# Attention, gated experts, second attention and ternary feed-forward over sixteen batches

A Trainium2 kernel in raw Bass, and a series of changes to it. Each change is traced through the code, then its result is given.

The kernel runs five phases in turn: `context`, `attention` for layer 0, `experts`, `attention` for layer 1 and `ternary_ffn`, over B = 16 batches of 128 rows. Inside a phase each engine has its own instruction stream, and counting semaphores order the streams. In `attention`, `run` pipelines the batches: PE makes scores, shifted scores and products in PSUM, ACT takes exponentials and copies banks to SBUF, DVE takes maxima, splits them and normalises, Pool fills `v_aug` and clears the rows of the maxima, and SP loads rows into four slots. The class `Queries` prepares layer 1's queries per group of four batches: statistics, `root`, normalise, turn, project, copy, `leave`, `split`, and a store to `q_dram`. Groups 0 to 2 are prepared in `experts`, with group 2's store left to the second attention, and group 3 (`last`) inside the second attention.

## The inputs

The reference program's inputs, by name, type and shape:

~~~text
x: float32 [16, 128, 128]
ctx_1024: float32 [16, 128, 128]
mask_BxS2_if1: int32 [16, 128]
L0_xattn_Wq: float32 [128, 128]
L0_xattn_bq: float32 [128]
L0_xattn_Wk: float32 [128, 128]
L0_xattn_bk: float32 [128]
L0_xattn_Wv: float32 [128, 128]
L0_xattn_bv: float32 [128]
L0_xattn_Wo: float32 [128, 128]
L0_xattn_bo: float32 [128]
L0_ffn_norm_weight: float32 [128]
L0_ffn_gate_w: float32 [8, 128]
L0_ffn_w1: float32 [8, 256, 128]
L0_ffn_b1: float32 [8, 256]
L0_ffn_w2: float32 [8, 128, 256]
L0_ffn_b2: float32 [8, 128]
L1_xattn_Wq: float32 [128, 128]
L1_xattn_Wk: float32 [128, 128]
L1_xattn_Wv: float32 [128, 128]
L1_xattn_Wo: float32 [128, 128]
L1_ffn_w_gate: float32 [512, 128]
L1_ffn_w_up: float32 [512, 128]
L1_ffn_w_down: float32 [128, 512]
~~~

## The kernel

This version passes the check below. Parts that the changes do not touch are left out, as marked.

~~~python
from contextlib import ExitStack
import concourse.bass as bass
from concourse import mybir
ALU = mybir.AluOpType
ACT = mybir.ActivationFunctionType
AX_X = mybir.AxisListType.X
F32 = mybir.dt.float32
BF16 = mybir.dt.bfloat16
I32 = mybir.dt.int32
U32 = mybir.dt.uint32
P = 128
B = 16
T = B * P
D = 128
H = 16
DK = D // H
HQ = 4
NQ = H // HQ
G = 4
NG = B // G
GT = G * P
E = 8
HID = 256
M = HID // P
F = 512
FK = F // P
EPS_LN = 1e-5
EPS_RMS = 1e-6
SCALE = 1.0 / DK ** 0.5
MASKED = -1e30
MAGIC = 1.5 * 2.0 ** 23
PARTS = 3
PRODUCTS = PARTS * PARTS * DK
ROW_MAX = 96
ROW_MASK = ROW_MAX + PARTS
K_PARTS = 5
SLOTS = 4
STAT_STEPS = 7
def wait(eng, sem, value):
    if isinstance(value, int) and value <= 0:
        return
    eng.wait_ge(sem, value)
def exists(b):
    return not isinstance(b, int) or 0 <= b < B
def of_slot(b, r, slots, each):
    return (b - r) * (each // slots) + each
def batch_of(x_all, b):
    return x_all[:, bass.ds(b, 1), :].rearrange("p b d -> p (b d)")
# ... lines 49 to 54 left out
    def settle(self):
        wait(self.eng, self.sem, self.base + self.n)
# ... lines 57 to 88 left out
UNITS = [("k", 0), ("k", 1), ("q", 0), ("k", 2), ("q", 1), ("k", 3), ("q", 2), ("q", 3)]
EARLY = 5
def store_unit(sp, c, n, sem):
    kind, g = UNITS[n]
    store_parts(sp, c[kind + "_dram"][0], g * G, c["parts"][:, n], K_PARTS if kind == "k" else PARTS, sem)
class Queries:
    def __init__(self, nc, ctx, c):
        def sb(name, shape, dt):
            return ctx.enter_context(nc.sbuf_tensor("q1_" + name, shape, dt))
        def sem(name):
            return ctx.enter_context(nc.semaphore("q1_" + name))
        self.c = c
        self.full, self.rest = sb("full", [P, GT], F32), sb("rest", [P, GT], F32)
        self.xn, self.xn_t = sb("xn", [P, G, D], F32), sb("xn_t", [P, GT], F32)
        self.st, self.mean, self.tmp = sb("st", [P, G, 6], F32), sb("mean", [P, G], F32), sb("tmp", [P, G], F32)
        self.vareps, self.rstd = sb("vareps", [P, G], F32), sb("rstd", [P, G], F32)
        self.st_ready, self.stats_step, self.xn_ready, self.turned, self.xt_ready = (
            sem("st_ready"), sem("stats_step"), sem("xn_ready"), sem("turned"), sem("xt_ready"))
        self.done, self.copied, self.rest_ready, self.split_step = (
            sem("done"), sem("copied"), sem("rest_ready"), sem("split_step"))
        self.stored = [sem(f"stored{n}") for n in range(3)]
    def parts(self, g):
        return self.c["parts"][:, bass.ds(NG + g, 1)].rearrange("p g r s -> p (g r) s")
    def stats(self, dve, g):
        for j in range(G):
            dve.bn_stats(self.st[:, j, :], batch_of(self.c["x"], g * G + j)).then_inc(self.st_ready, 1)
    def variance(self, dve, g):
        wait(dve, self.st_ready, (g + 1) * G)
        mean_and_variance(dve, self.stats_step, g * (STAT_STEPS + 1), self.st, self.mean[:], self.vareps[:], self.tmp[:])
    def root(self, pool, g):
        wait(pool, self.stats_step, g * (STAT_STEPS + 1) + STAT_STEPS)
        pool.tensor_tensor(self.rstd[:], self.vareps[:], self.c["half"][:, 0:G], ALU.pow).then_inc(self.stats_step, 1)
    def normalise(self, dve, g):
        wait(dve, self.stats_step, (g + 1) * (STAT_STEPS + 1))
        for j in range(G):
            dve.tensor_scalar(self.xn[:, j, :], batch_of(self.c["x"], g * G + j), self.mean[:, j:j + 1],
                              self.rstd[:, j:j + 1], ALU.subtract, ALU.mult).then_inc(self.xn_ready, 1)
    def turn(self, pe, g, bank):
        wait(pe, self.xn_ready, (g + 1) * G)
        for j in range(G):
            last = pe.transpose(bank[:, j * P:(j + 1) * P], self.xn[:, j, :], self.c["ident"][:])
        last.then_inc(self.turned, 1)
    def copy_turned(self, act, g, bank):
        wait(act, self.turned, g + 1)
        act.activation(self.xn_t[:], bank, ACT.Copy).then_inc(self.xt_ready, 1)
    def project(self, pe, g, bank):
        wait(pe, self.xt_ready, g + 1)
        pe.matmul(bank, self.c["attn_w"][:, 1, 0, :], self.xn_t[:], start=True, stop=True).then_inc(self.done, 1)
    def copy(self, act, g, bank):
        wait(act, self.done, g + 1)
        act.activation(self.parts(g)[:, 0, :], bank, ACT.Copy).then_inc(self.copied, 1)
        act.activation(self.full[:], bank, ACT.Copy).then_inc(self.copied, 1)
    def leave(self, pool, g):
        wait(pool, self.copied, 2 * (g + 1))
        pool.tensor_tensor(self.rest[:], self.full[:], self.parts(g)[:, 0, :], ALU.subtract).then_inc(self.rest_ready, 1)
    def split(self, dve, g):
        wait(dve, self.rest_ready, g + 1)
        dve.tensor_copy(self.parts(g)[:, 1, :], self.rest[:]).then_inc(self.split_step, 1)
        wait(dve, self.split_step, 2 * g + 1)
        dve.tensor_tensor(self.parts(g)[:, 2, :], self.rest[:], self.parts(g)[:, 1, :], ALU.subtract)\
           .then_inc(self.split_step, 1)
    def store(self, sp, g, signal):
        wait(sp, self.split_step, 2 * (g + 1))
        store_parts(sp, self.c["q_dram"][1], g * G, self.parts(g), PARTS, signal)
class Tokens:
    STEPS = STAT_STEPS + 3
    def __init__(self, nc, ctx, c):
        def sb(name, shape):
            return ctx.enter_context(nc.sbuf_tensor("tok_" + name, shape, F32))
# ... lines 158 to 160 left out
        self.stats_step, self.tk_ready, self.scale_ready = (
            ctx.enter_context(nc.semaphore("tok_" + n)) for n in ("stats_step", "tk_ready", "scale_ready"))
    def variance(self, dve, g, stages=(0, 1, 2)):
        cols = bass.ds(g * G, G)
        mean_and_variance(dve, self.stats_step, g * self.STEPS, self.c["st"][:, cols, :],
                          self.c["mean"][:, cols], self.c["vareps"][:, cols], self.tmp[:, cols], stages)
    def square(self, dve, g, stages=(0, 1)):
        cols, vareps = bass.ds(g * G, G), self.c["vareps"]
        for stage in stages:
            dve.wait_ge(self.stats_step, g * self.STEPS + STAT_STEPS + stage)
            if stage == 0:
                dve.tensor_scalar(self.tmp[:, cols], vareps[:, cols], -EPS_LN, None, ALU.add).then_inc(self.stats_step, 1)
            else:
                dve.scalar_tensor_tensor(out=vareps[:, bass.ds(g * G + B, G)], in0=vareps[:, cols], scalar=EPS_RMS,
                                         in1=self.tmp[:, cols], op0=ALU.mult, op1=ALU.add).then_inc(self.stats_step, 1)
    def root(self, pool, g):
        def both(tile):
            return tile[:].rearrange("p (n b) -> p n b", n=2)[:, :, bass.ds(g * G, G)]
        wait(pool, self.stats_step, g * self.STEPS + STAT_STEPS + 2)
        pool.tensor_tensor(both(self.c["rstd"]), both(self.c["vareps"]), self.c["half"][:, 0:2 * G]
                           .rearrange("p (n b) -> p n b", n=2), ALU.pow).then_inc(self.stats_step, 1)
    def normalise(self, dve, g, batches=range(G)):
        wait(dve, self.stats_step, (g + 1) * self.STEPS)
        for j in batches:
            b = g * G + j
            dve.tensor_scalar(batch_of(self.tk, b), batch_of(self.c["x"], b), self.c["mean"][:, bass.ds(b, 1)],
                              self.c["rstd"][:, bass.ds(b + B, 1)], ALU.subtract, ALU.mult).then_inc(self.tk_ready, 1)
    def scales(self, dve):
        dve.tensor_scalar(self.x_scl[:], self.c["rstd"][:, 0:B], 1.0, None, ALU.add).then_inc(self.scale_ready, 1)
        dve.scalar_tensor_tensor(out=self.x_off[:], in0=self.c["mean"][:], scalar=-1.0,
                                 in1=self.c["rstd"][:, 0:B], op0=ALU.mult, op1=ALU.mult).then_inc(self.scale_ready, 1)
    def piece(self, dve, g, n):
        if n < 3:
            self.variance(dve, g, (n,))
# ... lines 195 to 200 left out
class Inputs:
    STEPS = 5
    def __init__(self, nc, ctx, c):
        def sb(name, shape):
            return ctx.enter_context(nc.sbuf_tensor("in_" + name, shape, F32))
# ... lines 206 to 209 left out
        self.stats_step, self.xh_ready, self.scale_step = (
            ctx.enter_context(nc.semaphore("in_" + n)) for n in ("stats_step", "xh_ready", "scale_step"))
    def of_group(self, tile, g):
        return tile[:, bass.ds(g * G, G)]
    def variance(self, dve, g, stages=(0, 1, 2)):
        mean_and_variance(dve, self.stats_step, g * (STAT_STEPS + 1), self.c["st"][:, bass.ds(g * G, G), :],
                          *(self.of_group(tile, g) for tile in (self.c["mean"], self.c["vareps"], self.tmp)), stages)
    def root(self, pool, g):
        wait(pool, self.stats_step, g * (STAT_STEPS + 1) + STAT_STEPS)
        pool.tensor_tensor(self.of_group(self.c["rstd"], g), self.of_group(self.c["vareps"], g), self.c["half"][:, 0:G],
                           ALU.pow).then_inc(self.stats_step, 1)
    def normalise(self, dve, g, batches=range(G)):
        wait(dve, self.stats_step, (g + 1) * (STAT_STEPS + 1))
        for j in batches:
            b = g * G + j
            dve.tensor_scalar(batch_of(self.xh, b), batch_of(self.c["x"], b), self.c["mean"][:, bass.ds(b, 1)],
                              self.c["rstd"][:, bass.ds(b, 1)], ALU.subtract, ALU.mult).then_inc(self.xh_ready, 1)
    def scales(self, dve, g, stages=(0, 1, 2)):
# ... lines 228 to 230 left out
        for stage in stages:
# ... lines 232 to 239 left out
            else:
# ... lines 241 to 244 left out
                assert ch.n == self.STEPS
    def piece(self, dve, g, n):
        if n < 3:
            self.variance(dve, g, (n,))
        elif n in (5, 6):
            self.normalise(dve, g, ((0, 1), (2, 3))[n - 5])
        elif n in (7, 8, 9):
            self.scales(dve, g, (n - 7,))
def main_kernel(nc, t):
    with ExitStack() as ctx:
        def sb(name, shape, dt):
            return ctx.enter_context(nc.sbuf_tensor(name, shape, dt))
        c = {
# ... lines 258 to 276 left out
            "weights_in": ctx.enter_context(nc.semaphore("weights_in")),
            "late_stored": ctx.enter_context(nc.semaphore("late_stored")),
            "parts": sb("parts", [P, 2 * NG, PARTS, GT], BF16),
            "parts_stored": ctx.enter_context(nc.semaphore("parts_stored")),
            "rows_in": [[ctx.enter_context(nc.semaphore(f"rows_in{layer}_{r}")) for r in range(SLOTS)]
                        for layer in range(2)],
            "k_dram": nc.dram_tensor("k_dram", (2, B, K_PARTS, P, P), BF16).ap(),
            "q_dram": nc.dram_tensor("q_dram", (2, B, PARTS, P, P), BF16).ap(),
            "mask_dram": nc.dram_tensor("mask_dram", (B, P), BF16).ap(),
# ... lines 286 to 293 left out
def context(nc, t, c):
    x_all, ident, identb, upper = c["x"], c["ident"], c["identb"], c["upper"]
    attn_w, k_rows, q_rows, ctx_t, mean, rstd = (c["attn_w"], c["k_rows"], c["q_rows"], c["ctx_t"], c["mean"], c["rstd"])
    with ExitStack() as ph:
        def sb(name, shape, dt):
            return ph.enter_context(nc.sbuf_tensor(name, shape, dt))
        def sem(name):
            return ph.enter_context(nc.semaphore(name))
        N = len(UNITS)
# ... lines 303 to 309 left out
        ps_p = ph.enter_context(nc.psum_tensor("ps_p", [P, 2, GT], F32))
        ps_x = ph.enter_context(nc.psum_tensor("ps_x", [P, 2, GT], F32))
        ps_v = ph.enter_context(nc.psum_tensor("ps_v", [P, 2, GT], F32))
# ... lines 313 to 363 left out
        def _(pool):
            pool.memset(ident[:], 0.0).then_inc(made, 1)
            pool.memset(identb[:], 0.0).then_inc(made, 1)
            pool.memset(upper[:], 0.0).then_inc(made, 1)
            pool.memset(c["lower"][:], 0.0).then_inc(made, 1)
            pool.memset(c["half"][:], -0.5).then_inc(consts, 1)
            pool.memset(c["ones"][:], 1.0).then_inc(consts, 1)
            pool.memset(c["zero"][:], 0).then_inc(consts, 1)
            pool.wait_ge(made, 4)
            for tile in (ident, identb):
                pool.affine_select(out=tile[:], in_=tile[:], compare_op=ALU.not_equal, fill=1.0, base=0,
                                   pattern=[[-1, P]], channel_multiplier=1).then_inc(consts, 1)
            pool.affine_select(out=upper[:], in_=upper[:], compare_op=ALU.is_ge, fill=MASKED, base=0,
                               pattern=[[-1, P]], channel_multiplier=1).then_inc(consts, 1)
            pool.affine_select(out=c["lower"][:], in_=c["lower"][:], compare_op=ALU.is_ge, fill=MASKED, base=0,
                               pattern=[[1, P]], channel_multiplier=-1).then_inc(consts, 1)
            pool.memset(one_rows[:], 1.0).then_inc(ones_ready, 1)
            pool.memset(q_rows[:, 0:2].rearrange("p s h t -> p (s h t)").bitcast(U32), 0).then_inc(rows_clear, 1)
            pool.wait_ge(consts, 7)
            for n in range(N):
                for g in {1: (0, 1), 2: (2, 3)}.get(n, ()):
                    pool.wait_ge(stats_step, STAT_STEPS)
                    cols = slice(g * G, (g + 1) * G)
                    pool.tensor_tensor(rstd[:, cols], c["vareps"][:, cols], c["half"][:, cols], ALU.pow)\
                        .then_inc(stats_step, 1)
                pool.wait_ge(copied, 2 * (n + 1))
                pool.tensor_tensor(rest[:, n], full[:, n], parts[:, n, 0], ALU.subtract).then_inc(rest_ready, 1)
        @block.vector
        def _(dve):
# ... lines 393 to 399 left out
            def values(g):
                dve.wait_ge(v_done, g + 1)
                dve.wait_ge(row_in, 32)
                dve.tensor_tensor(c["v"][:, 0, g * G:(g + 1) * G, :], ps_v[:, g % 2, :].rearrange("p (b d) -> p b d", b=G),
                                  c["row_bias"][:, 0, :].unsqueeze(1).to_broadcast([P, G, D]), ALU.add)\
                   .then_inc(v_ready, 1)
            def normalise(g):
                dve.wait_ge(stats_step, STAT_STEPS + g + 1)
                for b in range(g * G, (g + 1) * G):
                    dve.tensor_scalar(xn[:, b, :], x_all[:, b, :], mean[:, b:b + 1], rstd[:, b:b + 1],
                                      ALU.subtract, ALU.mult).then_inc(xn_ready, 1)
            def split(n):
                dve.wait_ge(rest_ready, n + 1)
                dve.tensor_copy(parts[:, n, 1], rest[:, n]).then_inc(split_step, 1)
                dve.wait_ge(split_step, 2 * n + 1)
                dve.tensor_tensor(parts[:, n, 2], rest[:, n], parts[:, n, 1], ALU.subtract).then_inc(split_step, 1)
# ... lines 416 to 434 left out
        def _(pe):
            def turn(g):
                pe.wait_ge(xn_ready, (g + 1) * G)
                wait(pe, xt_ready, g - 1)
                for j in range(G):
                    last = pe.transpose(ps_x[:, g % 2, j * P:(j + 1) * P], xn[:, g * G + j, :], ident[:])
                last.then_inc(t_done, 1)
# ... lines 442 to 447 left out
            for n, (kind, g) in enumerate(UNITS):
                wait(pe, copied, 2 * (n - 1))
                if kind == "k":
                    if g == 0:
# ... lines 452 to 469 left out
        def _(act):
            act.wait_ge(bias_in, 32)
            def copy_turned(g):
                act.wait_ge(t_done, g + 1)
                act.activation(xn_t[:, g, :], ps_x[:, g % 2, :], ACT.Copy).then_inc(xt_ready, 1)
            for n, (kind, g) in enumerate(UNITS):
                if kind == "q":
                    if g == 0:
                        copy_turned(0)
                    if g + 1 < NG:
                        copy_turned(g + 1)
                act.wait_ge(p_done, n + 1)
                bias = c["attn_bias"][:, 1:2] if kind == "k" else c["attn_bias"][:, 0:1]
                act.activation(parts[:, n, 0], ps_p[:, n % 2, :], ACT.Identity, bias=bias).then_inc(copied, 1)
                act.activation(full[:, n], ps_p[:, n % 2, :], ACT.Identity, bias=bias).then_inc(copied, 1)
def attention(nc, t, c, layer):
    x_all, ident, identb, attn_w = c["x"], c["ident"], c["identb"], c["attn_w"]
    k_rows, q_rows, rows_in = c["k_rows"], c["q_rows"], c["rows_in"][layer]
    with ExitStack() as ph:
        def sb(name, shape, dt):
            return ph.enter_context(nc.sbuf_tensor(f"{name}{layer}", shape, dt))
        def psum(name, shape, dt):
            return ph.enter_context(nc.psum_tensor(f"{name}{layer}", shape, dt))
        def sem(name):
            return ph.enter_context(nc.semaphore(f"{name}{layer}"))
        W = HQ * P
        VW = 32
# ... lines 497 to 520 left out
        st_ready, cleared, row_clear = sem("st_ready"), sem("cleared"), sem("row_clear")
        n_loads = 2 if layer == 0 else 3
        block = ph.enter_context(nc.Block())
        queries, last = c["q1"], NG - 1
        also = layer == 1
        inputs = c["tokens"] if layer == 0 else c["inputs"]
        def run(eng, step, after, beside=None):
            for b in range(-3, 2 + SLOTS):
                if b > -3:
                    step(b, b % SLOTS)
                if b in after:
                    after[b]()
            with eng.Fori(1, (B - 4) // SLOTS) as i:
                for j in range(SLOTS):
                    if beside:
                        beside(j, i - 1)
                    step(i * SLOTS + (2 + j), (2 + j) % SLOTS)
            for b in range(B - 2, B + 2):
                if beside:
                    beside(b - (B - 2), NG - 2)
                step(b, b % SLOTS)
        @block.sync
        def _(sp):
# ... lines 544 to 546 left out
            def load(b, r):
                sp.wait_ge(shifted, (b - SLOTS + 1) * NQ)
                load_rows(sp, c, layer, b, r)
                lay_maxima(b - 2, (r - 2) % SLOTS)
            if layer == 1:
                queries.store(sp, last - 1, queries.stored[2])
            lay_maxima(0, 0)
            lay_maxima(1, 1)
            if layer == 0:
                sp.wait_ge(c["parts_stored"], 16 * (2 * K_PARTS + PARTS))
            else:
                sp.wait_ge(queries.stored[1], 16 * PARTS)
            for b in range(SLOTS, 2 * SLOTS):
                load(b, b % SLOTS)
                if layer == 0 and b - SLOTS < len(UNITS) - EARLY:
                    store_unit(sp, c, EARLY + b - SLOTS, c["late_stored"])
                if layer == 1 and b == SLOTS:
                    queries.store(sp, last, queries.stored[2])
            if layer == 0:
                sp.wait_ge(c["late_stored"], 16 * (K_PARTS + 2 * PARTS))
            else:
                sp.wait_ge(queries.stored[2], 16 * PARTS * 2)
            with sp.Fori(2, B // SLOTS) as i:
                for r in range(SLOTS):
                    load(i * SLOTS + r, r)
            for b in range(B - 2, B):
                lay_maxima(b, b % SLOTS)
            if layer == 0:
                for key in ("gate_w", "norm_w", "b1", "b2", "w1", "w2"):
                    sp.dma_start(c[key][:], t[key]).then_inc(c["weights_in"] if key in ("w1", "w2") else gate_in, 16)
                for n, key in enumerate(("w_gate", "w_up")):
                    sp.dma_start(c["ffn_w"][:, n, :], t[key]).then_inc(c["weights_in"], 16)
# ... lines 579 to 582 left out
        def _(pe):
            def scores(b, q, r):
                n = b * NQ + q
                if q == 0:
                    wait(pe, rows_in[r], of_slot(b, r, SLOTS, 16 * n_loads))
                    wait(pe, row_clear, b - SLOTS + 1)
                wait(pe, max_done, n - 1)
                if layer == 1:
# ... lines 591 to 619 left out
                last.then_inc(pv_done, 1)
            def turn_maxima(b, s):
                wait(pe, neg_ready, b + 1)
                wait(pe, negt_ready, b)
                pe.transpose(ps_n[:, 0:P], neg_parts[:, s, :], identb[:]).then_inc(negt_done, 1)
            def turn_back(b, s):
                wait(pe, ot_ready, b + 1)
                wait(pe, o_step, 2 * b)
                for q in range(NQ):
                    last = pe.transpose(ps_o[:, q * P:(q + 1) * P], o_t[:, s, q * P:(q + 1) * P], ident[:])
                last.then_inc(ot_back, 1)
            def turn_output(b, s):
                wait(pe, o_step, 2 * b + 2)
                wait(pe, x_ready, b)
                pe.transpose(ps_y[:, 0:P], o[:, s, :], ident[:]).then_inc(oot_done, 1)
            def project(b, s):
                wait(pe, oot_ready, b + 1)
                pe.matmul(ps_y[:, P:2 * P], oo_t[:, s, :], attn_w[:, layer, 3, :], start=True, stop=True)\
                  .then_inc(y_done, 1)
            def step(b, r):
                s = r % 2
                for q in range(NQ):
                    if exists(b + 2):
                        scores(b + 2, q, (r + 2) % SLOTS)
                    if q == 0 and exists(b - 1):
                        values(b - 1, NQ - 1, 1 - s)
                    if exists(b):
                        shifted_scores(b, q, r)
                    if q == 1 and exists(b - 2):
                        turn_output(b - 2, s)
                    if q > 0 and exists(b):
                        values(b, q - 1, s)
                    if q == 1 and exists(b + 1):
                        turn_maxima(b + 1, 1 - s)
                    if q == 2 and exists(b - 2):
                        project(b - 2, s)
                    if q == 2 and exists(b - 1):
                        turn_back(b - 1, 1 - s)
            run(pe, step, {-2: lambda: queries.turn(pe, last, ps_o[:]),
                           -1: lambda: queries.project(pe, last, ps_o[:]),
                           0: lambda: pe.wait_ge(queries.copied, 2 * NG)} if also else {})
        @block.vector
        def _(dve):
            dve.wait_ge(cleared, 1)
            def maxima(b, q, s):
                n = b * NQ + q
                wait(dve, scored, n + 1)
                dve.tensor_reduce(neg[:, s, q * HQ:(q + 1) * HQ], ps_s[:, q % 2, :].rearrange("p (h k) -> p h k", h=HQ),
                                  AX_X, ALU.max, negate=True).then_inc(max_done, 1)
            def split(b, s):
                ch = Chain(dve, neg_step, b * 3)
                wait(dve, max_done, (b + 1) * NQ)
                ch.step(dve.tensor_copy(neg_parts[:, s, 0:H], neg[:, s, :]))
                ch.settle()
                ch.step(dve.tensor_tensor(neg_rest[:, s, :], neg[:, s, :], neg_parts[:, s, 0:H], ALU.subtract))
                ch.settle()
                ch.step(dve.tensor_copy(neg_parts[:, s, H:2 * H], neg_rest[:, s, :]))
                ch.settle()
                dve.tensor_tensor(neg_parts[:, s, 2 * H:3 * H], neg_rest[:, s, :], neg_parts[:, s, H:2 * H],
                                  ALU.subtract).then_inc(neg_ready, 1)
            def normalise_output(b, s):
                wait(dve, ot_back, b + 1)
                heads = ps_o[:].rearrange("p (h c) -> p h c", h=H)
                dve.reciprocal(inv[:, s, :], heads[:, :, DK]).then_inc(o_step, 1)
                wait(dve, o_step, 2 * b + 1)
                dve.tensor_tensor(o[:, s, :].rearrange("p (h d) -> p h d", h=H), heads[:, :, 0:DK],
                                  inv[:, s, :].unsqueeze(2).to_broadcast([P, H, DK]), ALU.mult).then_inc(o_step, 1)
            def residual(b):
                wait(dve, y_done, b + 1)
                dve.tensor_tensor(batch_of(x_all, b), ps_y[:, P:2 * P], batch_of(x_all, b), ALU.add).then_inc(x_ready, 1)
            def stats(b):
                dve.bn_stats(batch_of(c["st"], b), batch_of(x_all, b)).then_inc(st_ready, 1)
            piece = []
            def step(b, r):
                s = r % 2
                for q in range(NQ):
                    if q == 3 and exists(b - 2):
                        residual(b - 2)
                        wait(dve, x_ready, b - 1)
                    if q == 3 and piece and layer == 0:
                        piece[0](1)
                    if exists(b + 2):
                        maxima(b + 2, q, s)
                    if q == 3 and exists(b - 2):
                        stats(b - 2)
                    if q == 3 and exists(b - 1):
                        normalise_output(b - 1, 1 - s)
                    if q == 2 and piece and layer == 0:
                        piece[0](0)
                    if q < 3 and piece and layer == 1:
                        piece[0](q)
                piece.clear()
                if exists(b + 2):
                    split(b + 2, s)
            def normalise_queries():
                queries.stats(dve, last)
                queries.variance(dve, last)
                queries.normalise(dve, last)
            def beside(j, g):
                if j == 0:
                    wait(dve, st_ready, (g + 1) * G)
                piece[:] = [lambda q: inputs.piece(dve, g, (2 if layer == 0 else 3) * j + q)]
            run(dve, step, {-3: normalise_queries,
                            0: lambda: queries.split(dve, last)} if also else {1: lambda: dve.wait_ge(bias_added, 1)},
                beside)
        @block.scalar
        def _(act):
            def exponentials(b, q):
                n = b * NQ + q
                wait(act, shifted, n + 1)
                wait(act, pv_done, n - NQ + 1)
                act.activation(probs[:, q, :], ps_e[:, q % 2, :], ACT.Exp, scale=SCALE).then_inc(exp_done, 1)
            def copy_sums(b, s):
                wait(act, pv_done, (b + 1) * NQ)
                act.activation(o_t[:, s, :], ps_v[:], ACT.Copy).then_inc(ot_ready, 1)
            def copy_maxima(b, r):
                s = r % 2
                wait(act, negt_done, b + 1)
                wait(act, neg_laid[(r - 2) % SLOTS], of_slot(b - 2, (r - 2) % SLOTS, SLOTS, 16))
                act.activation(neg_t[:, s, :], ps_n[0:PARTS * H, 0:P], ACT.Copy).then_inc(negt_ready, 1)
            def copy_output(b, s):
                wait(act, oot_done, b + 1)
                act.activation(oo_t[:, s, :], ps_y[:, 0:P], ACT.Copy).then_inc(oot_ready, 1)
            def step(b, r):
                s = r % 2
                for q in range(NQ):
                    if q == 0 and exists(b - 1):
                        copy_sums(b - 1, 1 - s)
                    if exists(b):
                        exponentials(b, q)
                    if q == 1 and exists(b - 2):
                        copy_output(b - 2, s)
                    if q == 1 and exists(b + 1):
                        copy_maxima(b + 1, (r + 1) % SLOTS)
            run(act, step, {-2: lambda: queries.copy_turned(act, last, ps_o[:]),
                            -1: lambda: queries.copy(act, last, ps_o[:])} if also else {})
        @block.gpsimd
        def _(pool):
            pool.memset(neg_parts[:], 0.0).then_inc(cleared, 1)
            if also:
                queries.root(pool, last)
            pool.memset(v_aug[:], 0.0).then_inc(cleared, 1)
            pool.wait_ge(cleared, 2)
            pool.memset(v_aug[:, :, :, DK:DK + 1], 1.0).then_inc(cleared, 1)
            pool.wait_ge(cleared, 3)
            def fill(b, s):
                wait(pool, pv_done, (b - 1) * NQ)
                wait(pool, row_clear, b - 2)
                pool.tensor_copy(v_aug[:, s, :, 0:DK],
                                 c["v"][:, layer, bass.ds(b, 1), :].rearrange("p b (h d) -> p (b h) d", h=H))\
                    .then_inc(vaug_ready, 1)
            def clear_maxima(b, r):
                wait(pool, vaug_ready, b + 3 if exists(b + 2) else B)
                zeros = c["zero"][ROW_MAX:ROW_MASK, 0:1].to_broadcast([PARTS, H * P // 2])
                pool.tensor_tensor(q_rows[ROW_MAX:ROW_MASK, r].rearrange("p h t -> p (h t)").bitcast(I32), zeros, zeros,
                                   ALU.add).then_inc(row_clear, 1)
            def step(b, r):
                if exists(b + 1):
                    fill(b + 1, 1 - r % 2)
                if exists(b - 1) and exists(b + 1):
                    clear_maxima(b - 1, (r - 1) % SLOTS)
            def add_bias():
                pool.wait_ge(row_clear, 1)
                pool.tensor_tensor(x_all[:], x_all[:], c["row_bias"][:, 1, :].unsqueeze(1).to_broadcast([P, B, D]),
                                   ALU.add).then_inc(bias_added, 1)
                pool.wait_ge(bias_added, 1)
            def beside(j, g):
                if j == (2 if layer == 0 else 1):
                    wait(pool, row_clear, B - 2 if isinstance(g, int) else (g + 1) * G + 1 + j)
                    inputs.root(pool, g)
                    wait(pool, inputs.stats_step, (g + 1) * (Tokens.STEPS if layer == 0 else STAT_STEPS + 1))
            run(pool, step, {0: lambda: queries.leave(pool, last)} if also else {1: add_bias}, beside)
def experts(nc, t, c):
    x_all, ident, mean, rstd, vareps = c["x"], c["ident"], c["mean"], c["rstd"], c["vareps"]
    attn_w, ctx_t, w1, w2, ffn_w = c["attn_w"], c["ctx_t"], c["w1"], c["w2"], c["ffn_w"]
    gate_w, norm_w, b1, b2 = c["gate_w"], c["norm_w"], c["b1"], c["b2"]
    with ExitStack() as ph:
        def sb(name, shape, dt):
            return ph.enter_context(nc.sbuf_tensor(name, shape, dt))
        def sem(name):
            return ph.enter_context(nc.semaphore(name))
        wtmp = sb("wtmp", [P, 3, F], F32)
        wsum, winv = sb("wsum", [P, 3], F32), sb("winv", [P, 3], F32)
        tok_t = sb("tok_t", [P, T], F32)
# ... lines 804 to 814 left out
        ps_h = ph.enter_context(nc.psum_tensor("ps_h", [P, 2, GT], F32))
        ps_y = ph.enter_context(nc.psum_tensor("ps_ym", [P, 2, GT], F32))
        ps_c = ph.enter_context(nc.psum_tensor("ps_c", [P, GT], F32))
        ps_b = ph.enter_context(nc.psum_tensor("ps_b", [P, GT], F32))
        ps_g = ph.enter_context(nc.psum_tensor("ps_g", [P, GT], F32))
        ps_q = ph.enter_context(nc.psum_tensor("ps_q", [P, GT], F32))
# ... lines 821 to 827 left out
        cg_ready, ct_done, ct_ready, b_done, b_read = (
            sem("cg_ready"), sem("ct_done"), sem("ct_ready"), sem("b_done"), sem("b_read"))
        queries = c["q1"]
        block = ph.enter_context(nc.Block())
        lent = (ps_q, ps_c)
        @block.sync
        def _(sp):
            for g in range(NG):
                sp.wait_ge(k_split, 2 * (g + 1))
                store_parts(sp, c["k_dram"][1], g * G, k_parts[:, g], K_PARTS, k_stored)
            queries.store(sp, 0, queries.stored[0])
            sp.wait_ge(k_stored, 16 * K_PARTS * NG)
            sp.wait_ge(queries.stored[0], 16 * PARTS)
            for b in range(SLOTS):
                load_rows(sp, c, 1, b, b)
            queries.store(sp, 1, queries.stored[1])
        @block.gpsimd
        def _(pool):
            pool.iota(rank_i[:], pattern=[[-1, E]], base=E, channel_multiplier=0).then_inc(rank_ready, 1)
            pool.wait_ge(rank_ready, 1)
            pool.tensor_copy(rank[:], rank_i[:]).then_inc(rank_ready, 1)
            tokens.root(pool, NG - 1)
            for g in range(NG):
                pool.wait_ge(k_copied, 2 * (g + 1))
                pool.tensor_tensor(k_rest[:, g], k_full[:, g], k_parts[:, g, 0], ALU.subtract).then_inc(k_rest_ready, 1)
            with pool.Fori(0, NG - 1) as g:
                queries.root(pool, g)
                queries.leave(pool, g)
        @block.vector
        def _(dve):
# ... lines 858 to 909 left out
            def group(g, first=False):
                wait(dve, y_read, g * E * G)
                wait(dve, ct_done, g)
                dve.tensor_copy(c_g[:], comb[:, bass.ds(g * G, G), :]).then_inc(cg_ready, 1)
                if not first:
                    queries.stats(dve, g - 1)
                dve.wait_ge(cg_ready, g + 1)
                for e in range(E):
                    n = g * E + e
                    dve.wait_ge(y_done, n + 1)
                    for j in range(G):
                        wait(dve, y_read, (n - 1) * G + j + 1)
                        dve.scalar_tensor_tensor(out=batch_of(x_all, g * G + j), in0=ps_y[:, e % 2, j * D:(j + 1) * D],
                                                 scalar=c_g[:, j, e:e + 1], in1=batch_of(x_all, g * G + j),
                                                 op0=ALU.mult, op1=ALU.add).then_inc(y_read, 1)
                    if e == 3:
                        dve.wait_ge(b_done, g + 1)
                        dve.wait_ge(y_read, (n + 1) * G)
                        x_g = x_all[:, bass.ds(g * G, G), :]
                        dve.tensor_tensor(x_g, ps_b[:].rearrange("p (j d) -> p j d", j=G), x_g, ALU.add).then_inc(b_read, 1)
                        dve.wait_ge(b_read, g + 1)
                    if first and e == 0:
                        dve.wait_ge(sums_done, 1)
                        qs.step(dve.tensor_scalar(c["w_scale"][:], ps_b[:, 0:3], 1.0 / (D * F), 1e-5, ALU.mult, ALU.max))
                    if first and e >= E - NG:
                        split_keys(e - (E - NG))
                    if not first:
                        if e == 0:
                            queries.variance(dve, g - 1)
                        if e == 2:
                            queries.normalise(dve, g - 1)
                        if e == E - 1:
                            queries.split(dve, g - 1)
            qs = Chain(dve, quant_step, 0)
            group(0, first=True)
            qs.settle()
            qs.step(dve.reciprocal(winv[:], c["w_scale"][:]))
            qs.settle()
            for n in range(3):
                qs.step(dve.tensor_scalar(wtmp[:, n, :], ffn_w[:, n, :], winv[:, n:n + 1], 1.0, ALU.mult, ALU.min))
            qs.settle()
            qs.step(dve.tensor_scalar(wtmp[:], wtmp[:], -1.0, MAGIC, ALU.max, ALU.add))
            qs.settle()
            qs.step(dve.tensor_scalar(c["ffn_wq"][:], wtmp[:], -MAGIC, None, ALU.add))
            with dve.Fori(1, NG) as g:
                group(g)
# ... lines 956 to 1017 left out
            def group(g, first=False):
                if not first:
                    hidden(g, 0)
                for e in range(E):
                    if e + 1 < E:
                        hidden(g, e + 1)
                    if first and e == 0:
                        context_group(0)
                        pe.wait_ge(wsum_ready, 3)
                        pe.matmul(ps_b[:, 0:3], c["ones"][:], wsum[:], start=True, stop=True).then_inc(sums_done, 1)
                    if e == 2:
                        if first:
                            pe.wait_ge(v_ready, 1)
                        turn_weights(g)
                    if e == 3:
                        if first:
                            pe.wait_ge(quant_step, 1)
                        bias(g)
                    out(g, e)
                    if first and 3 <= e < 3 + NG - 1:
                        if e == 3:
                            pe.wait_ge(ct_ready, 1)
                        pe.wait_ge(k_copied, 2 * (e - 2))
                        pe.wait_ge(v_ready, e - 2)
                        context_group(e - 2)
                    if not first:
                        if e == 3:
                            queries.turn(pe, g - 1, ps_c[:])
                        if e == 4:
                            queries.project(pe, g - 1, ps_q[:])
# ... lines 1048 to 1081 left out
            def group(g, first=False):
                for e in range(E):
                    if not (first and e < 2):
                        activate(g, e)
                    if e == 2:
                        act.wait_ge(ct_done, g + 1)
                        wait(act, b_done, g)
                        act.activation(c_t[:], ps_c[0:E, :], ACT.Copy).then_inc(ct_ready, 1)
                    if first and 4 <= e < 4 + NG - 1:
                        copy_context(e - 3)
                    if not first:
                        if e == 4:
                            queries.copy_turned(act, g - 1, ps_c[:])
                        if e == 5:
                            queries.copy(act, g - 1, ps_q[:])
# ... lines 1097 to 1099 left out
def ternary_ffn(nc, t, c):
    x_all, ident, inputs = c["x"], c["ident"], c["inputs"]
    with ExitStack() as ph:
        def sb(name, shape, dt):
            return ph.enter_context(nc.sbuf_tensor(name, shape, dt))
        def sem(name):
            return ph.enter_context(nc.semaphore(name))
# ... lines 1107 to 1112 left out
        ps_t = ph.enter_context(nc.psum_tensor("ps_tf", [P, 2, F], F32))
        ps_g = ph.enter_context(nc.psum_tensor("ps_gf", [P, 2, F], F32))
        ps_u = ph.enter_context(nc.psum_tensor("ps_uf", [P, 2, F], F32))
        ps_d = ph.enter_context(nc.psum_tensor("ps_df", [P, 2, F], F32))
# ... lines 1117 to 1123 left out
        block = ph.enter_context(nc.Block())
        def run(eng, step, head):
            for h in range(NG):
                head(h)
                step(h, h % 4)
            head(NG)
            with eng.Fori(1, B // 4) as i:
                for j in range(4):
                    step(i * 4 + j, j)
            for h in range(B, B + 4):
                step(h, h % 4)
        @block.gpsimd
        def _(pool):
            pool.memset(magic[:, 0:1], MAGIC).then_inc(magic_ready, 1)
            pool.memset(magic[:, 1:2], -MAGIC).then_inc(magic_ready, 1)
            inputs.root(pool, NG - 1)
# ... lines 1140 to 1232 left out
        def _(pe):
# ... lines 1234 to 1244 left out
            def gate_and_up(b, s):
# ... lines 1246 to 1248 left out
                pe.matmul(ps_u[:, s, :], x_b, c["ffn_wq"][:, 1, :], start=True, stop=True).then_inc(gu_done, 1)
            def turn(b, s):
                wait(pe, gr_ready, b + 1)
                wait(pe, gt_ready, b - 1)
                for k in range(FK):
                    last = pe.transpose(ps_t[:, s, k * P:(k + 1) * P], gr[:, s, k * P:(k + 1) * P], ident[:])
                last.then_inc(gt_done, 1)
# ... lines 1256 to 1270 left out
        def _(sp):
            with sp.Fori(0, B) as b:
                sp.wait_ge(out_ready, b + 1)
                sp.dma_start(t["out"][bass.ds(b, 1)].rearrange("b s d -> (b s) d"), batch_of(x_all, b))\
                  .then_inc(stored, 16)
            sp.wait_ge(stored, 16 * B)
def kernel(x, ctx_1024, mask_BxS2_if1, L0_xattn_Wq, L0_xattn_bq, L0_xattn_Wk, L0_xattn_bk, L0_xattn_Wv,
# ... lines 1278 to 1306 left out
    for name, value in a.items():
        value = np.ascontiguousarray(value)
        arrays[f"in_{name}"] = value
        t[name] = nc.dram_tensor(f"in_{name}", value.shape, mb.dt.from_np(value.dtype), kind="ExternalInput").ap()
    t["out"] = nc.dram_tensor("out", (B, P, D), mb.dt.float32, kind="ExternalOutput").ap()
# ... lines 1312 to 1314 left out
~~~

## The check

Each version is built for the chip and then run in the instruction-level simulator with its race detector on. The run must end, and the outputs must be finite and agree with the reference within bounds. A version can fail by a data race (a PSUM bank conflict among them), a semaphore race, a deadlock, NaN or inf, wrong values, a read of memory that it has not written, or a refusal by the build. The simulator fills memory that was never written with NaN and refuses most reads of bytes that still belong to an earlier tile.

## Change 1, to the kernel above

~~~diff
--- before.py
+++ after.py
@@ -109,8 +109,8 @@
         self.stored = [sem(f"stored{n}") for n in range(3)]
     def parts(self, g):
         return self.c["parts"][:, bass.ds(NG + g, 1)].rearrange("p g r s -> p (g r) s")
-    def stats(self, dve, g):
-        for j in range(G):
+    def stats(self, dve, g, batches=range(G)):
+        for j in batches:
             dve.bn_stats(self.st[:, j, :], batch_of(self.c["x"], g * G + j)).then_inc(self.st_ready, 1)
     def variance(self, dve, g):
         wait(dve, self.st_ready, (g + 1) * G)
@@ -118,9 +118,9 @@
     def root(self, pool, g):
         wait(pool, self.stats_step, g * (STAT_STEPS + 1) + STAT_STEPS)
         pool.tensor_tensor(self.rstd[:], self.vareps[:], self.c["half"][:, 0:G], ALU.pow).then_inc(self.stats_step, 1)
-    def normalise(self, dve, g):
+    def normalise(self, dve, g, batches=range(G)):
         wait(dve, self.stats_step, (g + 1) * (STAT_STEPS + 1))
-        for j in range(G):
+        for j in batches:
             dve.tensor_scalar(self.xn[:, j, :], batch_of(self.c["x"], g * G + j), self.mean[:, j:j + 1],
                               self.rstd[:, j:j + 1], ALU.subtract, ALU.mult).then_inc(self.xn_ready, 1)
     def turn(self, pe, g, bank):
@@ -560,7 +560,7 @@
                 load(b, b % SLOTS)
                 if layer == 0 and b - SLOTS < len(UNITS) - EARLY:
                     store_unit(sp, c, EARLY + b - SLOTS, c["late_stored"])
-                if layer == 1 and b == SLOTS:
+                if layer == 1 and b == SLOTS + 2:
                     queries.store(sp, last, queries.stored[2])
             if layer == 0:
                 sp.wait_ge(c["late_stored"], 16 * (K_PARTS + 2 * PARTS))
@@ -629,6 +629,8 @@
                     last = pe.transpose(ps_o[:, q * P:(q + 1) * P], o_t[:, s, q * P:(q + 1) * P], ident[:])
                 last.then_inc(ot_back, 1)
             def turn_output(b, s):
+                if also and isinstance(b, int) and b == 0:
+                    pe.wait_ge(queries.copied, 2 * NG)
                 wait(pe, o_step, 2 * b + 2)
                 wait(pe, x_ready, b)
                 pe.transpose(ps_y[:, 0:P], o[:, s, :], ident[:]).then_inc(oot_done, 1)
@@ -655,9 +657,8 @@
                         project(b - 2, s)
                     if q == 2 and exists(b - 1):
                         turn_back(b - 1, 1 - s)
-            run(pe, step, {-2: lambda: queries.turn(pe, last, ps_o[:]),
-                           -1: lambda: queries.project(pe, last, ps_o[:]),
-                           0: lambda: pe.wait_ge(queries.copied, 2 * NG)} if also else {})
+            run(pe, step, {0: lambda: queries.turn(pe, last, ps_y[:]),
+                           1: lambda: queries.project(pe, last, ps_y[:])} if also else {})
         @block.vector
         def _(dve):
             dve.wait_ge(cleared, 1)
@@ -711,17 +712,17 @@
                 piece.clear()
                 if exists(b + 2):
                     split(b + 2, s)
+            def measure_queries():
+                piece[:] = [lambda q: queries.stats(dve, last, ((0, 1), (2, 3))[q]) if q < 2
+                            else queries.variance(dve, last)]
             def normalise_queries():
-                queries.stats(dve, last)
-                queries.variance(dve, last)
-                queries.normalise(dve, last)
+                piece[:] = [lambda q: queries.normalise(dve, last, ((0, 1), (2, 3))[q]) if q < 2 else None]
             def beside(j, g):
                 if j == 0:
                     wait(dve, st_ready, (g + 1) * G)
                 piece[:] = [lambda q: inputs.piece(dve, g, (2 if layer == 0 else 3) * j + q)]
-            run(dve, step, {-3: normalise_queries,
-                            0: lambda: queries.split(dve, last)} if also else {1: lambda: dve.wait_ge(bias_added, 1)},
-                beside)
+            run(dve, step, {-2: measure_queries, -1: normalise_queries, 2: lambda: queries.split(dve, last)} if also
+                else {1: lambda: dve.wait_ge(bias_added, 1)}, beside)
         @block.scalar
         def _(act):
             def exponentials(b, q):
@@ -751,13 +752,11 @@
                         copy_output(b - 2, s)
                     if q == 1 and exists(b + 1):
                         copy_maxima(b + 1, (r + 1) % SLOTS)
-            run(act, step, {-2: lambda: queries.copy_turned(act, last, ps_o[:]),
-                            -1: lambda: queries.copy(act, last, ps_o[:])} if also else {})
+            run(act, step, {0: lambda: queries.copy_turned(act, last, ps_y[:]),
+                            1: lambda: queries.copy(act, last, ps_y[:])} if also else {})
         @block.gpsimd
         def _(pool):
             pool.memset(neg_parts[:], 0.0).then_inc(cleared, 1)
-            if also:
-                queries.root(pool, last)
             pool.memset(v_aug[:], 0.0).then_inc(cleared, 1)
             pool.wait_ge(cleared, 2)
             pool.memset(v_aug[:, :, :, DK:DK + 1], 1.0).then_inc(cleared, 1)
@@ -788,7 +787,7 @@
                     wait(pool, row_clear, B - 2 if isinstance(g, int) else (g + 1) * G + 1 + j)
                     inputs.root(pool, g)
                     wait(pool, inputs.stats_step, (g + 1) * (Tokens.STEPS if layer == 0 else STAT_STEPS + 1))
-            run(pool, step, {0: lambda: queries.leave(pool, last)} if also else {1: add_bias}, beside)
+            run(pool, step, {-1: lambda: queries.root(pool, last), 1: lambda: queries.leave(pool, last)} if also else {1: add_bias}, beside)
 def experts(nc, t, c):
     x_all, ident, mean, rstd, vareps = c["x"], c["ident"], c["mean"], c["rstd"], c["vareps"]
     attn_w, ctx_t, w1, w2, ffn_w = c["attn_w"], c["ctx_t"], c["w1"], c["w2"], c["ffn_w"]
@@ -938,7 +937,7 @@
                             queries.variance(dve, g - 1)
                         if e == 2:
                             queries.normalise(dve, g - 1)
-                        if e == E - 1:
+                        if e == E - 2:
                             queries.split(dve, g - 1)
             qs = Chain(dve, quant_step, 0)
             group(0, first=True)
~~~

The last query group's work in the second attention moves to later steps, its bank becomes `ps_y`, and its store and the experts' `queries.split` shift position. Two things are to be checked: whether `turn_output` first writes `ps_y` only after both `queries.copy` reads, and whether `queries.leave`, issued behind `clear_maxima` on Pool without a wait on `row_clear`, is fully ordered.

On PE, `run` places `queries.turn` behind step 0 and `queries.project` behind step 1, and `turn_output(b - 2, s)` first exists in step 2. There `b` is the integer 0, so `pe.wait_ge(queries.copied, 2 * NG)` precedes the transpose. Groups 0 to 2 left `copied` at 6; 8 needs both activations of the last `queries.copy`. Both reads of `ps_y` precede that write.

On Pool, step 1 issues `fill(2, 0)`, then `clear_maxima(0, 0)`, which reads three rows of `c["zero"]` from `ROW_MAX` = 96 and raises `row_clear`. `queries.leave` follows and waits only for `copied` >= 8. PE's first positive wait on `row_clear` is in `scores(4)`, behind `queries.project`, so `copied` carries no news of it.

The Trainium skill's GPSIMD reference says that consecutive Pool instructions are no barrier between Q7 cores, and lists partitions 96-111 as within reach of core 0 as well as of core 6, which owns them. The kernel itself treats the three-row instruction as one that a 128-row one must wait for: in the same place of layer 0 `add_bias` waits for `row_clear` >= 1 ahead of its add, and `beside` waits on `row_clear` ahead of `inputs.root`. `queries.leave`, a 128-row subtract in which core 6 reads 96-111, has no such wait. If the three rows fall to core 0, both cores may read those sixteen partitions together, which is a race.

Verdict: it fails with a data race.

Result: the version failed with a data race.

~~~text
RaceCondition: Serialization hazard (Pool instruction with Q7 core 0 reading SBUF partitions 96-111 then Pool instruction with Q7 core 6 reading SBUF partitions 96-111): the earlier instruction is Pool instruction #88 and engine Pool is only synchronized with Pool instructions through #87 when the current instruction issues; two Q7 cores both reading, or both writing, the same 16 SBUF partitions at the same time can corrupt data and hang the Pool engine (seen on trn2 hardware). Make the Pool engine wait for the earlier instruction's completion before it issues the current one.
Earlier instruction:
I-6202 :  PL TensorTensor wait:S[vaug_ready1]>=3 out=[dt.int32@q_rows_set+393216:[[4096, 3], [1, 1024]]] in=[dt.int32@zero_set+96:[[1, 3], [0, 1024]], dt.int32@zero_set+96:[[1, 3], [0, 1024]]] op=AluOpType.add  update:S[row_clear1]++1
[cut]
~~~

## Change 2, to the kernel above

~~~diff
--- before.py
+++ after.py
@@ -560,7 +560,7 @@
                 load(b, b % SLOTS)
                 if layer == 0 and b - SLOTS < len(UNITS) - EARLY:
                     store_unit(sp, c, EARLY + b - SLOTS, c["late_stored"])
-                if layer == 1 and b == SLOTS:
+                if layer == 1 and b == SLOTS + 2:
                     queries.store(sp, last, queries.stored[2])
             if layer == 0:
                 sp.wait_ge(c["late_stored"], 16 * (K_PARTS + 2 * PARTS))
@@ -629,6 +629,8 @@
                     last = pe.transpose(ps_o[:, q * P:(q + 1) * P], o_t[:, s, q * P:(q + 1) * P], ident[:])
                 last.then_inc(ot_back, 1)
             def turn_output(b, s):
+                if also and isinstance(b, int) and b == 0:
+                    pe.wait_ge(queries.copied, 2 * NG)
                 wait(pe, o_step, 2 * b + 2)
                 wait(pe, x_ready, b)
                 pe.transpose(ps_y[:, 0:P], o[:, s, :], ident[:]).then_inc(oot_done, 1)
~~~

The second attention stores the last query group two loads later, and `turn_output` for batch 0 gains a wait on `queries.copied`. Two things are to be checked: whether the last group's rows reach `q_dram` before the loads that read them, and whether the wait on `queries.copied` in `turn_output` is always met by ACT work that does not depend on that transpose.

The last group is g = 3, batches 12 to 15. With `b == SLOTS + 2` its store stands behind `load(6)` and waits for `split_step` >= 8, which DVE reaches in `queries.split` after step 0. After `load(7)` comes `sp.wait_ge(queries.stored[2], 16 * PARTS * 2)`, a count of 96. The stores of groups 2 and 3 add 48 each, so 96 means that both have landed in full. Only then does `sp.Fori(2, B // SLOTS)` issue loads 8 to 15; loads 4 to 7 read group 1, covered by `queries.stored[1]`. Every row is in `q_dram` before its load.

`turn_output(0, s)` belongs to PE's step 2. ACT calls `queries.copy` after step -1, and before it ACT's steps hold only `copy_maxima(0, 0)`, whose `neg_laid` count is 0 and whose `negt_done` comes from PE's step -1. The copy needs `done` >= 4 from `queries.project`, also placed after PE's step -1. Its two activations lift `copied` from 6 to 8, and PE already waits for 8 after step 0. The new wait finds its count reached.

Verdict: it passes the check.

Result: the version passed the check.

## Change 3, on top of change 2

~~~diff
--- before.py
+++ after.py
@@ -109,8 +109,8 @@
         self.stored = [sem(f"stored{n}") for n in range(3)]
     def parts(self, g):
         return self.c["parts"][:, bass.ds(NG + g, 1)].rearrange("p g r s -> p (g r) s")
-    def stats(self, dve, g):
-        for j in range(G):
+    def stats(self, dve, g, batches=range(G)):
+        for j in batches:
             dve.bn_stats(self.st[:, j, :], batch_of(self.c["x"], g * G + j)).then_inc(self.st_ready, 1)
     def variance(self, dve, g):
         wait(dve, self.st_ready, (g + 1) * G)
@@ -118,9 +118,9 @@
     def root(self, pool, g):
         wait(pool, self.stats_step, g * (STAT_STEPS + 1) + STAT_STEPS)
         pool.tensor_tensor(self.rstd[:], self.vareps[:], self.c["half"][:, 0:G], ALU.pow).then_inc(self.stats_step, 1)
-    def normalise(self, dve, g):
+    def normalise(self, dve, g, batches=range(G)):
         wait(dve, self.stats_step, (g + 1) * (STAT_STEPS + 1))
-        for j in range(G):
+        for j in batches:
             dve.tensor_scalar(self.xn[:, j, :], batch_of(self.c["x"], g * G + j), self.mean[:, j:j + 1],
                               self.rstd[:, j:j + 1], ALU.subtract, ALU.mult).then_inc(self.xn_ready, 1)
     def turn(self, pe, g, bank):
@@ -657,9 +657,8 @@
                         project(b - 2, s)
                     if q == 2 and exists(b - 1):
                         turn_back(b - 1, 1 - s)
-            run(pe, step, {-2: lambda: queries.turn(pe, last, ps_o[:]),
-                           -1: lambda: queries.project(pe, last, ps_o[:]),
-                           0: lambda: pe.wait_ge(queries.copied, 2 * NG)} if also else {})
+            run(pe, step, {0: lambda: queries.turn(pe, last, ps_y[:]),
+                           1: lambda: queries.project(pe, last, ps_y[:])} if also else {})
         @block.vector
         def _(dve):
             dve.wait_ge(cleared, 1)
@@ -713,17 +712,17 @@
                 piece.clear()
                 if exists(b + 2):
                     split(b + 2, s)
+            def measure_queries():
+                piece[:] = [lambda q: queries.stats(dve, last, ((0, 1), (2, 3))[q]) if q < 2
+                            else queries.variance(dve, last)]
             def normalise_queries():
-                queries.stats(dve, last)
-                queries.variance(dve, last)
-                queries.normalise(dve, last)
+                piece[:] = [lambda q: queries.normalise(dve, last, ((0, 1), (2, 3))[q]) if q < 2 else None]
             def beside(j, g):
                 if j == 0:
                     wait(dve, st_ready, (g + 1) * G)
                 piece[:] = [lambda q: inputs.piece(dve, g, (2 if layer == 0 else 3) * j + q)]
-            run(dve, step, {-3: normalise_queries,
-                            0: lambda: queries.split(dve, last)} if also else {1: lambda: dve.wait_ge(bias_added, 1)},
-                beside)
+            run(dve, step, {-2: measure_queries, -1: normalise_queries, 2: lambda: queries.split(dve, last)} if also
+                else {1: lambda: dve.wait_ge(bias_added, 1)}, beside)
         @block.scalar
         def _(act):
             def exponentials(b, q):
@@ -753,13 +752,11 @@
                         copy_output(b - 2, s)
                     if q == 1 and exists(b + 1):
                         copy_maxima(b + 1, (r + 1) % SLOTS)
-            run(act, step, {-2: lambda: queries.copy_turned(act, last, ps_o[:]),
-                            -1: lambda: queries.copy(act, last, ps_o[:])} if also else {})
+            run(act, step, {0: lambda: queries.copy_turned(act, last, ps_y[:]),
+                            1: lambda: queries.copy(act, last, ps_y[:])} if also else {})
         @block.gpsimd
         def _(pool):
             pool.memset(neg_parts[:], 0.0).then_inc(cleared, 1)
-            if also:
-                queries.root(pool, last)
             pool.memset(v_aug[:], 0.0).then_inc(cleared, 1)
             pool.wait_ge(cleared, 2)
             pool.memset(v_aug[:, :, :, DK:DK + 1], 1.0).then_inc(cleared, 1)
@@ -785,12 +782,15 @@
                 pool.tensor_tensor(x_all[:], x_all[:], c["row_bias"][:, 1, :].unsqueeze(1).to_broadcast([P, B, D]),
                                    ALU.add).then_inc(bias_added, 1)
                 pool.wait_ge(bias_added, 1)
+            def leave_queries():
+                pool.wait_ge(row_clear, 1)
+                queries.leave(pool, last)
             def beside(j, g):
                 if j == (2 if layer == 0 else 1):
                     wait(pool, row_clear, B - 2 if isinstance(g, int) else (g + 1) * G + 1 + j)
                     inputs.root(pool, g)
                     wait(pool, inputs.stats_step, (g + 1) * (Tokens.STEPS if layer == 0 else STAT_STEPS + 1))
-            run(pool, step, {0: lambda: queries.leave(pool, last)} if also else {1: add_bias}, beside)
+            run(pool, step, {-1: lambda: queries.root(pool, last), 1: leave_queries} if also else {1: add_bias}, beside)
 def experts(nc, t, c):
     x_all, ident, mean, rstd, vareps = c["x"], c["ident"], c["mean"], c["rstd"], c["vareps"]
     attn_w, ctx_t, w1, w2, ffn_w = c["attn_w"], c["ctx_t"], c["w1"], c["w2"], c["ffn_w"]
@@ -940,7 +940,7 @@
                             queries.variance(dve, g - 1)
                         if e == 2:
                             queries.normalise(dve, g - 1)
-                        if e == E - 1:
+                        if e == E - 2:
                             queries.split(dve, g - 1)
             qs = Chain(dve, quant_step, 0)
             group(0, first=True)
~~~

The last query group's work in the second attention is spread over the steps, its bank becomes `ps_y`, `queries.leave` gets a wait on `row_clear`, and the experts' `queries.split` moves one expert earlier. Two things are to be checked: whether `ps_y` belongs to the queries alone until `queries.copied` is full, and whether the waits from `queries.root` to the SP store form no cycle.

PE calls `queries.turn` after step 0 and `queries.project` after step 1; the latter waits for `xt_ready` >= 4, raised once `copy_turned` has read the bank. `turn_output(0, s)` comes in step 2 behind `pe.wait_ge(queries.copied, 2 * NG)`, and 8 counts both reads in `queries.copy`. `project(0, s)` and `residual(0)` follow that transpose through `oot_ready` and `y_done`. Until then `ps_y` serves the queries alone.

DVE's step -1 measures and brings `stats_step` to 31. Pool's `queries.root` has ahead of it only memsets and `fill(0, 0)`, whose counts are not positive, and makes 32. DVE normalises in step 0, PE turns after it, ACT copies, PE projects after step 1, and ACT raises `copied` to 8.

`leave_queries` also needs `row_clear` >= 1, from Pool's own step 1, whose `fill(2, 0)` needs `pv_done` >= 4 from `values(0, 3, 0)` early in PE's step 1. DVE's step 2 needs batch 4's rows from `load(4)`; `queries.split` then makes `split_step` 8. SP waits for that behind `load(6)`, and the chain uses no later load, so no cycle closes. In `experts`, `queries.split` at `e == E - 2` stands behind the `y_done` of that expert; ahead of that `out` PE has issued `queries.project` at `e == 4` and ACT `queries.copy` at `e == 5`, so `rest_ready` needs nothing that DVE does later.

Verdict: it passes the check.

Result: the version passed the check.

## Change 4, on top of change 2

~~~diff
--- before.py
+++ after.py
@@ -629,8 +629,6 @@
                     last = pe.transpose(ps_o[:, q * P:(q + 1) * P], o_t[:, s, q * P:(q + 1) * P], ident[:])
                 last.then_inc(ot_back, 1)
             def turn_output(b, s):
-                if also and isinstance(b, int) and b == 0:
-                    pe.wait_ge(queries.copied, 2 * NG)
                 wait(pe, o_step, 2 * b + 2)
                 wait(pe, x_ready, b)
                 pe.transpose(ps_y[:, 0:P], o[:, s, :], ident[:]).then_inc(oot_done, 1)
~~~

The wait on `queries.copied` is taken out of `turn_output`, leaving the one that PE makes after step 0, and the store stays at the later load. Two things are to be checked: whether the remaining wait orders the `queries.copy` reads of `ps_o` before `turn_back` writes it, and whether `ps_y` is free of query data when `turn_output` writes it.

In the second attention PE and ACT hand `ps_o[:]` to the four query calls that take a bank. `queries.turn` stands after step -2 and `queries.project` after step -1, behind `xt_ready` >= 4, and PE makes `pe.wait_ge(queries.copied, 2 * NG)` after step 0. The experts left `copied` at 6, and the last `queries.copy` adds one per activation, so 8 means that both reads of `ps_o` are finished. `turn_back(b - 1, 1 - s)` first exists for b = 1, in step 1, behind that wait. The reads precede the write.

`ps_y` gets columns 0 to 127 from `turn_output` and 128 to 255 from `project`; `copy_output` and `residual` read them. No query call names it, so it holds no query data. `turn_output(b, s)` waits for `x_ready` >= b, which means `residual(b - 1)` has finished; that waited for `y_done`, and `project` before it for `oot_ready`, so `copy_output` has read too.

The store behind `load(6)` still comes ahead of the wait for 96 on `queries.stored[2]`, which guards loads 8 to 15.

Verdict: it passes the check.

Result: the version passed the check.

## Change 5, to the kernel above

~~~diff
--- before.py
+++ after.py
@@ -788,7 +788,7 @@
                     wait(pool, row_clear, B - 2 if isinstance(g, int) else (g + 1) * G + 1 + j)
                     inputs.root(pool, g)
                     wait(pool, inputs.stats_step, (g + 1) * (Tokens.STEPS if layer == 0 else STAT_STEPS + 1))
-            run(pool, step, {0: lambda: queries.leave(pool, last)} if also else {1: add_bias}, beside)
+            run(pool, step, {-1: lambda: queries.root(pool, last), 1: lambda: queries.leave(pool, last)} if also else {1: add_bias}, beside)
 def experts(nc, t, c):
     x_all, ident, mean, rstd, vareps = c["x"], c["ident"], c["mean"], c["rstd"], c["vareps"]
     attn_w, ctx_t, w1, w2, ffn_w = c["attn_w"], c["ctx_t"], c["w1"], c["w2"], c["ffn_w"]
@@ -938,7 +938,7 @@
                             queries.variance(dve, g - 1)
                         if e == 2:
                             queries.normalise(dve, g - 1)
-                        if e == E - 1:
+                        if e == E - 2:
                             queries.split(dve, g - 1)
             qs = Chain(dve, quant_step, 0)
             group(0, first=True)
~~~

In the second attention Pool calls `queries.root` also after step -1 and `queries.leave` after step 1; in the experts `queries.split` moves one expert earlier. Two things are to be checked: whether DVE, waiting on `rest_ready` after step 0, withholds nothing that Pool needs to reach `queries.leave`, and whether each write of `queries.rstd` is ordered against the reads in `queries.normalise`.

DVE calls `queries.split` after step 0 and waits for `rest_ready` >= 4; Pool's `queries.leave` now follows step 1. That step's `fill(2, 0)` needs `pv_done` >= 4, from `values(0, 3, 0)` at q == 0 of PE's step 1. In front of it `scores(3, 0, 3)` waits for `max_done` >= 11, and DVE's step 0 has brought 12. `clear_maxima(0, 0)` needs `vaug_ready` >= 3, Pool's own count. DVE withholds nothing.

The call of `queries.root` behind `memset(neg_parts[:], 0.0)` remains. It waits for 31, writes `rstd` and makes `stats_step` 32; `queries.normalise`, called after -3, waits for 32 and reads `rstd` four times. Pool meanwhile passes memsets and `fill(0, 0)`, with no wait on DVE, and calls `root` again after step -1. Its threshold 31 is already passed, so the second write is unordered against those reads. It stores the same values, but the detector counts unordered accesses as a race all the same.

A second fault follows: `queries.leave` comes behind `clear_maxima(0, 0)` without a wait on `row_clear`. Pool reaches that two steps later, so `rstd` is met first.

Verdict: it fails with a data race.

Result: the version failed with a data race.

~~~text
RaceCondition: Single-core race (core 0)
WRITE(q1_rstd) without proper synchronization with prior op READ(q1_rstd) which is DVE instruction #560, but this WRITE is only synchronized with DVE instructions through #559.
Prior Instruction I-5238 : DVE TensorScalarPtr wait:S[q1_stats_step]>=32 out=[dt.float32@q1_xn_set:[[512, 128], [1, 128]]] in=[dt.float32@x_all_set+1536:[[2048, 128], [1, 128]], dt.float32@q1_mean_set:[[4, 128], [1, 1]], dt.float32@q1_rstd_set:[[4, 128], [1, 1]]] op0=AluOpType.subtract reverse0=False op1=AluOpType.mult reverse1=False apply_transpose=False is_tensor_scalar_addr=False is_scalar_tensor_tensor=False is_tensor_tensor_scan=False negate_second_output=False  update:S[q1_xn_ready]++1
[cut]
~~~
